# A change to a kernel

A Trainium2 kernel in raw Bass. Each change is traced through the code before it is run; then its result is given, and at the end why.

## The inputs

The reference program's inputs, by name, type and shape:

~~~text
L0_attn_hidden_states: float32 [8, 256, 128]
L0_attn_conv_w: float32 [128, 4]
L0_attn_Wq: float32 [128, 64]
L0_attn_Wk: float32 [128, 64]
L0_attn_Wv: float32 [128, 128]
L0_attn_Wb: float32 [128, 4]
L0_attn_Wg: float32 [128, 128]
L0_attn_norm_w: float32 [32]
L0_attn_Wo: float32 [128, 128]
L0_ffn_Wq: float32 [16, 64, 128]
L0_ffn_Wk: float32 [16, 64, 128]
L0_ffn_Wv: float32 [8, 64, 128]
L0_ffn_Ws: float32 [16, 8, 128]
L0_ffn_Wd: float32 [16, 8, 128]
L0_ffn_Wo: float32 [8, 128, 64]
~~~

## The kernel

This version passes the check below. Parts that the changes do not touch are left out, as marked.

~~~python
import concourse.bass as bass
from concourse import mybir
from contextlib import ExitStack
F32 = mybir.dt.float32
F32R = mybir.dt.float32r
ALU = mybir.AluOpType
ACT = mybir.ActivationFunctionType
X = mybir.AxisListType.X
B, L, C = 8, 256, 128
P = 128
NT = L // P
H, DH, E = 16, 64, 8
NQ, NL = 4, 32
DV1 = DH + 1
NPAIR = H * DH // P
HD, DK, DV, CH = 4, 16, 32, 64
DP = 32
LEVELS = 6
NEG_BIG = -3.0e38
CONSTS, POOL_STEPS, DVE_FFN, DVE_DELTA, MASKS = 14, 5, 21, 54, 5
EPS = 1e-5
SETUP_JOBS = [("Wg", 1), ("Wv", 0), ("Wqk0", 4), ("Wqk2", 5), ("Wqk1", 4), ("Wqk3", 5), ("Wo0", 4), ("Wo1", 5)]
BETWEEN = {0: ["v", "weights", "keep"], 1: ["xT", "aT"], 2: ["low", "gate", "pv0"], 3: [("qk", 0), "omix2"],
           4: [("qk", 2), "omix3"], 5: [("shift", 1), ("qk", 4)], 6: [("shift", 3), ("qk", 6)], 7: [("shift", 5), ("qk", 7), "vmix0"], 8: [("shift", 7)]}
AFTER = {2: [("top", 0), "omix0", "pv1", "omix1", ("top", 1), "sigmoids"], 3: [("top", 2), ("qk", 1)],
         4: [("shift", 0), ("top", 3), "mix", "res", ("qk", 3)],
         5: [("shift", 2), "pvT", ("qk", 5)], 6: [("shift", 4)],
         7: [("shift", 6), "vmix1", "stats"], 8: ["vmix2", "mT", "vmix3", "normalize"]}
STAGE_OF = {"weights": "output", "aT": "output", "res": "output", "keep": "attend", "v": "attend", "stats": "norm", "normalize": "norm"}
STAGE_OF.update({f"omix{j}": "output" for j in range(4)})
FFN_ORDER = []
for k in range(9):
    if k < 8:
        FFN_ORDER.append(("attend", ("scores", k)))
    FFN_ORDER += [(STAGE_OF.get(what, "front"), what) for what in BETWEEN.get(k, ())]
    if k:
        FFN_ORDER.append(("attend", ("values", k - 1)))
    FFN_ORDER += [(STAGE_OF.get(what, "front"), what) for what in AFTER.get(k, ())]
FFN_BANKS, side = {}, 0
for stage, what in FFN_ORDER:
    name, c = what if isinstance(what, tuple) else (what, None)
    if what == "mT":
        FFN_BANKS[what] = [("mT", 2)]
    elif what in ("xT", "gate", "pv0", "pv1", "res") or name == "qk" or name[1:4] == "mix":
        FFN_BANKS[what] = [(f"qk{c}" if name == "qk" else what, side)]
        side = 1 - side
# ... lines 47 to 52 left out
def ffn_jobs(stages):
    return [job for stage, what in FFN_ORDER if stage in stages for job in FFN_BANKS.get(what, ())]
INVERSE = [(w, k, t) for k in range(1, LEVELS)
           for w, t in ([("T", 0), ("T", 1), ("U", 0), ("V", 0), ("U", 1), ("V", 1)] if k < LEVELS - 1 else
                        [("T", 0), ("T", 1), ("V", 0), ("V", 1)])]
SCAN_AT = {0: ["S1"], 2: ["ws1"], 3: ["S2"], 4: ["ws2"], 6: ["S3"], 7: ["ws3"], 8: ["out"],
           9: ["square"], 13: ["gate"], 14: ["turn"], 16: ["residual"]}
FRONT_AT = {0: ["normalize"], 2: ["xT"], 3: ["conv3"], 4: ["conv2"], 5: ["conv1", "conv0"],
# ... lines 61 to 63 left out
DELTA_ORDER = [("scan", "start"), ("front", "stats")]
# ... lines 65 to 67 left out
DELTA_BANKS = {"S1": [("S1", 4)], "ws1": [("ws1", 5)], "S2": [("S2", 4)], "ws2": [("ws2", 5)], "S3": [("S3", 4)],
# ... lines 69 to 74 left out
def delta_jobs(stages, tag):
    return [(name + tag, b) for stage, step in DELTA_ORDER if stage in stages for name, b in DELTA_BANKS.get(step, ())]
def parts(order, marks):
    steps, taken, out = [what for _, what in order], set(), []
    for mark, extra in marks:
        part = set(steps[:steps.index(mark) + 1]) - taken
        taken |= part
        out.append((part, set(extra)))
    return out + [(set(steps) - taken, set())]
FIRST_INPUTS = {"xT", "low", "gate", "pv0", "pv1", ("top", 0), ("top", 1)}
CONVOLUTION = {"stats", "normalize", "xT", "conv3", "conv2", "conv1", "conv0", "silu"}
LAST_ATTENTION = parts(FFN_ORDER, [(("scores", 3), ["stats"]), (("scores", 4), ["normalize"]), (("values", 3), ["xT"]),
                                   (("scores", 5), ["conv3"]), (("values", 4), ["conv2"]), (("scores", 6), ["conv1", "conv0"]),
                                   (("scores", 7), ["silu"])])
LAST_MIX = parts(FFN_ORDER, [("omix0", ["proj", "norms"]), ("omix1", ["sigmoids0"]), ("omix2", ["sigmoids1"]), ("omix3", ["keys", "tq"])])
CONVOLVED = {what for _, what in DELTA_ORDER} - CONVOLUTION - set().union(*(extra for _, extra in LAST_MIX))
LAST_INVERSE = parts(DELTA_ORDER, [(INVERSE[0], ["stats"]), (INVERSE[1], ["normalize"]), (INVERSE[3], ["xT"]), (INVERSE[4], ["low", "gate"]),
                                   (INVERSE[7], ["pv0"]), (INVERSE[8], [("top", 0)]), (INVERSE[10], ["pv1", ("top", 1)]),
                                   (INVERSE[13], ["sigmoids"]), (INVERSE[14], [("top", 2)]), (INVERSE[16], [("top", 3)]),
                                   (INVERSE[19], ["mix"]), (INVERSE[21], ["pvT"])])
EARLY = set().union(*(extra for _, extra in LAST_INVERSE)) - {"stats", "normalize"}
EARLY_BANKS = [("xT", 6), ("gate", 7), ("pv0", 6), ("pv1", 7)]
LAST_SCAN = parts(DELTA_ORDER, [("S1", [("qk", 0)]), ("S2", [("qk", 1), ("shift", 0)]), ("S3", [("qk", 2), ("shift", 1)]),
                               ("ws3", [("qk", 3)]), ("out", [("shift", 2)]), ("square", [("shift", 3)]), ("gate", [("qk", 4)])])
FRONT_REST = {what for _, what in FFN_ORDER} - EARLY - set().union(*(extra for _, extra in LAST_SCAN))
class Chain:
    def __init__(self, eng, sem):
        self.eng, self.sem, self.base, self.i, self.per, self.n = eng, sem, 0, 0, 0, 0
    def loop(self, i, per):
        self.base, self.i, self.per, self.n = self.base + self.n, i, per, 0
    def end(self, times):
        assert self.n == self.per, self.n
        self.base, self.i, self.per, self.n = self.base + times * self.per, 0, 0, 0
    def link(self, ins):
        self.n += 1
        ins.then_inc(self.sem, 1)
        self.eng.wait_ge(self.sem, self.i * self.per + (self.base + self.n))
class Jobs:
    def __init__(self, jobs, base, times):
        self.base, self.per, self.at = dict(base), {b: 0 for b in range(8)}, {}
        for name, bank in jobs:
            self.at[name] = (bank, self.per[bank])
            self.per[bank] += 1
        self.end = {b: base[b] + times * self.per[b] for b in range(8)}
    def bank(self, name):
        return self.at[name][0]
    def before(self, name, i):
        bank, k = self.at[name]
        return i * self.per[bank] + (self.base[bank] + k)
    def done(self, name, i):
        bank, k = self.at[name]
        return i * self.per[bank] + (self.base[bank] + k + 1)
def build(nc, hid, conv_w, dWq, dWk, dWv, dWb, dWg, norm_w, dWo, fWq, fWk, fWv, fWs, fWd, fWo, out):
    with ExitStack() as ctx:
        def sb(name, shape, dt=F32):
            return ctx.enter_context(nc.sbuf_tensor(name, shape, dt))
        def sem(name):
            return ctx.enter_context(nc.semaphore(name))
        ident = sb("ident", [P, P])
        own16 = sb("own16", [P, 8])
        neg_half16 = sb("neg_half16", [P, NT * 2 * HD])
        tie = sb("tie", [P, E])
        self_f = sb("self_f", [P, H, P])
        sel = sb("sel", [P, H, P], F32R)
# ... lines 139 to 141 left out
        WgT = sb("WgT", [P, 2 * P])
        WoT = sb("WoT", [DH, E, P])
        x = sb("x", [P, B * NT, C])
        bdv = sb("bdv", [P, NL, 8, H])
        staged = bdv[:, :, :, :].rearrange("p l m h -> p (l m h)")
        wst = staged[:, 0:22 * C].rearrange("p (n c) -> p n c", c=C)
        wost = staged[:, 22 * C:22 * C + E * DH].rearrange("p (e d) -> p e d", d=DH)
        stat = sb("stat", [P, NT, 6])
        mv = sb("mv", [P, NT, 4])
# ... lines 151 to 166 left out
        sig = sb("sig", [P, NT, H, E])
        mix = sb("mix", [P, H, NT, E, 2])
        mixT = sb("mixT", [P, H, NL])
        pv = sb("pv", [P, NT, E, 2, DH])
        pvT = sb("pvT", [P, NL, DH])
        vm = sb("vm", [P, NL, DH])
        v = sb("v", [P, NT * H, DV1])
        negm = sb("negm", [P, NT, H])
        nmT = sb("nmT", [P, L], F32R)
        PT = sb("PT", [P, 4, NT, L])
        attn = sb("attn", [P, NT, H, DV1])
        rden = sb("rden", [P, NT * H])
        maskw = sb("maskw", [P, E, NT * H])
        maskT = sb("maskT", [P, E, NL])
        bdo = sb("bdo", [P, NL, 8, E])
        aT = sb("aT", [P, NL, DH])
        yT = sb("yT", [DH, NT, E, NQ, NL])
        convw = sb("convw", [P, 4])
        normw = sb("normw", [P, DV])
        dW = sb("dW", [P, 2 * HD * DK + 2 * HD * DV + HD])
        dWo_sb = sb("dWo_sb", [P, C])
        with nc.sbuf_tensor("qkh", [P, NPAIR, 2, L], F32R) as qkh, nc.sbuf_tensor("qkl", [P, NPAIR, 2, L], F32R) as qkl:
# ... lines 189 to 191 left out
        def over(tensor, at, *shape):
            n = 1
            for m in shape:
                n *= m
            names = "abcd"[:len(shape)]
            return tensor[:, at:at + n].rearrange(f"p ({' '.join(names)}) -> p {' '.join(names)}", **dict(zip(names, shape)))
# ... lines 198 to 210 left out
        TT = over(f_bdo, 0, NT, HD, P)
        WT = over(f_bdo, 1024, L)
        Uv = over(f_bdo, 1280, NT, P)
        U = over(f_bdo, 1536, NT, P)
        St = over(f_PT, 1536, 4, P)
        NPR = 2 * HD * DK + 2 * HD * DV + HD
# ... lines 217 to 224 left out
        hT = over(f_vm, 772, L)
        sqs = over(f_vm, 1028, NT, 2 * HD * DK)
        sg = over(f_vm, 1284, NT, HD * DV + HD)
        ss = over(f_vm, 1804, NT, 2 * HD)
        rn = over(f_vm, 1820, NT, 2 * HD)
        ms = over(f_vm, 1836, NT, HD)
        rr = over(f_vm, 1844, NT, HD)
        msc = over(f_vm, 1852, NT, HD)
        m3 = over(f_self, 0, 2, P)
        m0 = over(f_self, 384, P)
        mlev = over(f_self, 640, LEVELS - 1, P)
        mhead = over(f_self, 1280, P)
        bank = [ctx.enter_context(nc.psum_tensor(f"bank{b}", [P, 512], F32)) for b in range(8)]
        full = [sem(f"full{b}") for b in range(8)]
        free = [sem(f"free{b}") for b in range(8)]
        first_in = sem("first_in")
        hid_in = sem("hid_in")
        Wg_in = sem("Wg_in")
        Wv_in = sem("Wv_in")
        Wqk_in = sem("Wqk_in")
        Wo_in = sem("Wo_in")
        const_done = sem("const_done")
        wT_hi = sem("wT_hi")
        dve_step = sem("dve_step")
        pool_step = sem("pool_step")
        var_ready = sem("var_ready")
        rstd_ready = sem("rstd_ready")
        xn_ready = sem("xn_ready")
        xlo_ready = sem("xlo_ready")
        egate_ready = sem("egate_ready")
        mixT_ready = sem("mixT_ready")
        bdv_ready = sem("bdv_ready")
        pvT_ready = sem("pvT_ready")
        qkhi_ready = sem("qkhi_ready")
        v_ready = sem("v_ready")
        maskT_ready = sem("maskT_ready")
        bdo_ready = sem("bdo_ready")
        aT_ready = sem("aT_ready")
        masks_done = sem("masks_done")
        dw_in = sem("dw_in")
        sel_ready = sem("sel_ready")
        conv_ready = sem("conv_ready")
        hexp_ready = sem("hexp_ready")
# ... lines 268 to 277 left out
        stored = sem("stored")
        base = {b: 0 for b in range(8)}
        setup = Jobs(SETUP_JOBS, base, 1)
        def ffn_phase(base, early=()):
            phase = [Jobs([job for job in ffn_jobs(("front",)) if job[0] not in early], base, 1)]
            for stages, times in ((("attend", "front"), 1), (("attend", "front", "output"), B - 2), (("attend", "output"), 1), (("output",), 1)):
                phase.append(Jobs(ffn_jobs(stages), phase[-1].end, times))
            return phase
# ... lines 286 to 292 left out
        ffn.append(ffn_phase(delta[-1].end, [name for name, _ in EARLY_BANKS]))
        def layer(eng, ffn_turns, delta_turn, chain=None, setup_first=None, setup_rest=None, before_delta=None, before_first=None):
            def ffn_until_last(phase, turn):
                jobs = ffn[phase]
                turn(jobs[1], 0, 2, 1, 0, None)
                with eng.Fori(0, B - 3) as i:
                    if chain:
                        chain.loop(i, DVE_FFN)
                    turn(jobs[2], i, i + 3, i + 2, i + 1, i)
                if chain:
                    chain.end(B - 3)
                turn(jobs[2], B - 3, None, B - 1, B - 2, B - 3)
            turn = ffn_turns[0]
            turn(ffn[0][0], 0, 0, None, None, None)
            if setup_first:
                setup_first()
            turn(ffn[0][0], 0, None, 0, None, None, FIRST_INPUTS)
            if setup_rest:
                setup_rest()
            turn(ffn[0][0], 0, 1, 0, None, None, {what for _, what in FFN_ORDER} - FIRST_INPUTS)
            ffn_until_last(0, turn)
            if before_delta:
                before_delta()
            for ffn_part, front_part in LAST_ATTENTION:
                turn(ffn[0][3], 0, None, None, B - 1, B - 2, ffn_part)
                delta_turn(delta[0], 0, "", None, None, 0, 1, front_part)
            if before_first:
                before_first()
            for ffn_part, front_part in LAST_MIX:
                turn(ffn[0][4], 0, None, None, None, B - 1, ffn_part)
                delta_turn(delta[0], 0, "", None, None, 0, 1, front_part)
            delta_turn(delta[0], 0, "", None, None, 0, 1, CONVOLVED)
            delta_turn(delta[1], 0, "", 0, None, 1, 0)
            with eng.Fori(0, B // 2 - 1) as i:
                if chain:
                    chain.loop(i, DVE_DELTA)
                delta_turn(delta[2], i, "a", 2 * i + 1, 2 * i, 2 * i + 2, 1)
                delta_turn(delta[2], i, "b", 2 * i + 2, 2 * i + 1, 2 * i + 3, 0)
            if chain:
                chain.end(B // 2 - 1)
            turn = ffn_turns[1]
            for inverse_part, front_part in LAST_INVERSE:
                delta_turn(delta[3], 0, "", B - 1, B - 2, None, 1, inverse_part)
                turn(delta[3], 0, 0, 0, None, None, front_part)
            for scan_part, front_part in LAST_SCAN:
                delta_turn(delta[4], 0, "", None, B - 1, None, 0, scan_part)
                turn(ffn[1][0], 0, None, 0, None, None, front_part)
            turn(ffn[1][0], 0, 1, 0, None, None, FRONT_REST)
            ffn_until_last(1, turn)
            turn(ffn[1][3], 0, None, None, B - 1, B - 2)
            turn(ffn[1][4], 0, None, None, None, B - 1)
        CREDIT = {b: 0 if b < 2 else 1 for b in range(8)}
        def turn(eng, jobs, name, i):
            b = jobs.bank(name)
            n = jobs.before(name, i) + CREDIT[b]
            if isinstance(n, int) and n == 0:
                return
            eng.wait_ge(free[b], n)
        def filled(eng, jobs, name, i):
            eng.wait_ge(full[jobs.bank(name)], jobs.done(name, i))
        def moved(eng, jobs, name, i):
            b = jobs.bank(name)
            eng.wait_ge(free[b], jobs.done(name, i) + CREDIT[b])
        def all_moved(eng, jobs, names, i, but=None):
            last = {}
            for name in sorted(names, key=lambda name: jobs.at[name][1]):
                last[jobs.bank(name)] = name
            for b, name in last.items():
                if b != but:
                    moved(eng, jobs, name, i)
        def heads(h, part):
            return slice(DH * (h % 2), DH * (h % 2) + DH)
        block = ctx.enter_context(nc.Block())
        @block.sync
        def _(sp):
            sp.dma_start(x[:, 0:NT, :], hid[0:1].rearrange("b (n p) c -> p (b n) c", p=P)).then_inc(first_in, 16)
            sp.dma_start(wst[:, 0:8, :], fWq.rearrange("h d c -> (h d) c").rearrange("(n p) c -> p n c", p=P)).then_inc(Wqk_in, 16)
            sp.dma_start(wst[:, 8:16, :], fWk.rearrange("h d c -> (h d) c").rearrange("(n p) c -> p n c", p=P)).then_inc(Wqk_in, 16)
            sp.dma_start(wost[:, :, :], fWo.rearrange("e f d -> f e d")).then_inc(Wo_in, 16)
            sp.dma_start(x[:, NT:B * NT, :], hid[1:B].rearrange("b (n p) c -> p (b n) c", p=P)).then_inc(hid_in, 16)
            sp.dma_start(convw[:, :], conv_w).then_inc(dw_in, 16)
            sp.dma_start(normw[:, :], norm_w.unsqueeze(0).to_broadcast([P, DV])).then_inc(dw_in, 16)
            at = 0
            for w in (dWq, dWk, dWv, dWg, dWb):
                sp.dma_start(dW[:, at:at + w.shape[1]], w).then_inc(dw_in, 16)
                at += w.shape[1]
            sp.dma_start(dWo_sb[:, :], dWo).then_inc(dw_in, 16)
            cut = (B - 1) * NT
            moved(sp, ffn[1][3], "res", 0)
            sp.dma_start(out[0:B - 1].rearrange("b (n p) c -> p (b n) c", p=P), x[:, 0:cut, :]).then_inc(stored, 16)
            moved(sp, ffn[1][4], "res", 0)
            sp.dma_start(out[B - 1:B].rearrange("b (n p) c -> p (b n) c", p=P), x[:, cut:cut + NT, :]).then_inc(stored, 16)
            sp.wait_ge(stored, 2 * 16)
        @block.gpsimd
        def _(pool):
            step = Chain(pool, pool_step)
            pool.memset(neg_half16[:, :], -0.5).then_inc(const_done, 1)
            for e in range(E):
                pool.memset(tie[:, e:e + 1], float(E - e)).then_inc(const_done, 1)
            step.link(pool.memset(ident[:, :], 0.0))
            pool.affine_select(out=ident[:, :], in_=ident[:, :], compare_op=ALU.not_equal, fill=1.0,
                               base=0, pattern=[[-1, P]], channel_multiplier=1).then_inc(const_done, 1)
            step.link(pool.memset(own16[:, :], 1.0))
            step.link(pool.affine_select(out=own16[:, :], in_=own16[:, :], compare_op=ALU.is_ge, fill=0.0,
                                         base=0, pattern=[[-16, 8]], channel_multiplier=1))
            step.link(pool.affine_select(out=own16[:, :], in_=own16[:, :], compare_op=ALU.is_ge, fill=0.0,
                                         base=15, pattern=[[16, 8]], channel_multiplier=-1))
            step.link(pool.memset(self_f[:, :, :], 0.0))
            step.link(pool.affine_select(out=self_f[:, :, :], in_=self_f[:, :, :], compare_op=ALU.not_equal,
                                         fill=1.0, base=0, pattern=[[-1, H], [0, P]], channel_multiplier=1))
            pool.memset(mix[:, :, :, :, :], 0.0).then_inc(const_done, 1)
            pool.memset(pv[:, :, :, :, :], 0.0).then_inc(const_done, 1)
            pool.memset(v[:, :, DH:DV1], 1.0).then_inc(const_done, 1)
            pool.memset(nmT[:, :].bitcast(F32), 0.0).then_inc(const_done, 1)
            def masks():
                pool.wait_ge(sel_ready, 1)
                def keep(ap, base, pattern, channel, last=False):
                    ins = pool.affine_select(out=ap, in_=ap, compare_op=ALU.is_ge, fill=0.0, base=base, pattern=pattern,
                                             channel_multiplier=channel)
                    if last:
                        ins.then_inc(masks_done, 1)
                    else:
                        step.link(ins)
                step.link(pool.memset(m3[:, :, :], 1.0))
                step.link(pool.memset(m3[0:CH, :, CH:P], 0.0))
                keep(m3[:, 0, :], -1, [[1, P]], -1, True)
                keep(m3[:, 1, :], 0, [[1, P]], -1, True)
                step.link(pool.memset(mhead, 1.0))
                keep(mhead, 0, [[-DP, HD], [0, DV]], 1)
                keep(mhead, DP - 1, [[DP, HD], [0, DV]], -1, True)
                for k in range(1, LEVELS):
                    s, mask_k = 1 << k, mlev[:, k - 1, :]
                    halves = mask_k.rearrange("p (n two s) -> p n two s", two=2, s=s)
                    step.link(pool.memset(mask_k, 1.0))
                    step.link(pool.memset(halves[:, :, 1, :], 0.0))
                    keep(halves[:, :, 0, :], -s, [[-2 * s, P // (2 * s)], [0, s]], 1)
                    keep(halves[:, :, 0, :], 2 * s - 1, [[2 * s, P // (2 * s)], [0, s]], -1)
                step.link(pool.memset(m0, 0.0))
                odd = m0.rearrange("p (n two) -> p n two", two=2)[:, :, 1]
                step.link(pool.affine_select(out=odd, in_=odd, compare_op=ALU.not_equal, fill=1.0, base=0,
                                             pattern=[[-2, P // 2]], channel_multiplier=1))
                pool.wait_ge(const_done, CONSTS)
                pool.tensor_tensor(m0, ident[:, :], m0, ALU.subtract).then_inc(masks_done, 1)
                pool.tensor_tensor(mlev, ident[:, :].unsqueeze(1).to_broadcast([P, LEVELS - 1, P]), mlev, ALU.subtract).then_inc(masks_done, 1)
            def delta_turn(jobs, i, tag, inverse, scan, front, s, part=None):
                AA, XX = AA_of[1 - s], XX_of[1 - s]
                for stage, what in DELTA_ORDER:
                    if part is not None and what not in part:
                        continue
                    if stage == "front" and front is not None:
                        if what == "stats":
                            pool.wait_ge(var_ready, front + (B + 1))
                            pool.tensor_tensor(rstd[:, :], vare[:, :], neg_half16[:, 0:NT], ALU.pow).then_inc(rstd_ready, 1)
                        elif what == "norms":
                            pool.wait_ge(ss_ready, front + 1)
                            pool.tensor_tensor(rn[:, :, :], ss[:, :, :], neg_half16[:, :].rearrange("p (n g) -> p n g", n=NT),
                                               ALU.pow).then_inc(rn_ready, 1)
                    if stage == "scan" and scan is not None and what == "square":
                        pool.wait_ge(ms_ready, scan + 1)
                        pool.tensor_tensor(rr[:, :, :], ms[:, :, :], neg_half16[:, 0:NT * HD].rearrange("p (n g) -> p n g", n=NT),
                                           ALU.pow).then_inc(rr_ready, 1)
            def ffn_turn(phase):
                def turn_of(jobs, i, norm, front, attend, output, part=None):
                    for stage, what in FFN_ORDER:
                        if part is not None and what not in part:
                            continue
                        if norm is not None and what == "stats":
                            pool.wait_ge(var_ready, norm + (2 * phase * B + 1))
                            pool.tensor_tensor(rstd[:, :], vare[:, :], neg_half16[:, 0:NT], ALU.pow).then_inc(rstd_ready, 1)
                        elif stage == "front" and front is not None:
                            if what == "mix":
                                pool.wait_ge(mixT_ready, front + (phase * B + 1))
                                for j in range(0, NL, 8):
                                    pool.tensor_tensor(bdv[:, j:j + 8, :, :],
                                                       mixT[:, :, j:j + 8].rearrange("p h l -> p l h").unsqueeze(2).to_broadcast([P, 8, 8, H]),
                                                       own16[:, :].unsqueeze(1).unsqueeze(3).to_broadcast([P, 8, 8, H]),
                                                       ALU.mult).then_inc(bdv_ready, 1)
                        elif output is not None and what == "weights":
                            pool.wait_ge(maskT_ready, output + (phase * B + 1))
                            for j in range(0, NL, 8):
                                pool.tensor_tensor(bdo[:, j:j + 8, :, :],
                                                   maskT[:, :, j:j + 8].rearrange("p e l -> p l e").unsqueeze(2).to_broadcast([P, 8, 8, E]),
                                                   own16[:, :].unsqueeze(1).unsqueeze(3).to_broadcast([P, 8, 8, E]),
                                                   ALU.mult).then_inc(bdo_ready, 1)
                return turn_of
            layer(pool, (ffn_turn(0), ffn_turn(1)), delta_turn, setup_rest=masks)
        @block.vector
        def _(dve):
            step = Chain(dve, dve_step)
            for b in range(2, 8):
                dve.sem_inc(free[b], 1)
            def setup_first():
                dve.wait_ge(const_done, CONSTS)
            def setup_rest():
                dve.wait_ge(pool_step, POOL_STEPS)
                dve.tensor_copy(sel[:, :, :], self_f[:, :, :]).then_inc(sel_ready, 1)
                for n, j in enumerate((0, 2, 1, 3)):
                    b = setup.bank(f"Wqk{j}")
                    dve.wait_ge(wT_hi, n + 1)
                    dve.tensor_tensor(WTl[:, 4 * j:4 * j + 4, :], bank[b][:, :].rearrange("p (n c) -> p n c", c=P),
                                      WTh[:, 4 * j:4 * j + 4, :].bitcast(F32), ALU.subtract).then_inc(free[b], 1)
                dve.wait_ge(hid_in, 16)
            def layer_stats(i):
                for t in range(NT):
                    last = dve.bn_stats(stat[:, t, :], x[:, bass.ds(i * NT + t, 1), :].rearrange("p a c -> p (a c)"))
                step.link(last)
                dve.tensor_tensor(mv[:, :, 0], stat[:, :, 1], stat[:, :, 4], ALU.add)
                dve.tensor_tensor(mv[:, :, 1], stat[:, :, 1], stat[:, :, 4], ALU.subtract)
                step.link(dve.tensor_tensor(mv[:, :, 2], stat[:, :, 2], stat[:, :, 5], ALU.add))
                dve.tensor_scalar(mean[:, :], mv[:, :, 0], 0.5, None, ALU.mult)
                dve.scalar_tensor_tensor(mv[:, :, 3], mv[:, :, 1], 0.25, mv[:, :, 1], ALU.mult, ALU.mult)
                step.link(dve.tensor_scalar(mv[:, :, 2], mv[:, :, 2], 1.0 / C, EPS, ALU.mult, ALU.add))
                dve.tensor_tensor(vare[:, :], mv[:, :, 2], mv[:, :, 3], ALU.add).then_inc(var_ready, 1)
            def normalize(i, ln):
                dve.wait_ge(rstd_ready, ln + 1)
                for t in range(NT):
                    dve.tensor_scalar(xn[:, t, :], x[:, bass.ds(i * NT + t, 1), :].rearrange("p a c -> p (a c)"),
                                      mean[:, t:t + 1], rstd[:, t:t + 1], ALU.subtract, ALU.mult).then_inc(xn_ready, 1)
            def delta_turn(jobs, i, tag, inverse, scan, front, s, part=None):
                qk_w, v_w = 2 * HD * DK, HD * DV
                def heads_over(ap, width):
                    return ap.unsqueeze(3).to_broadcast([P, NT, HD, width])
                def by_head(ap, width):
                    return ap.rearrange("p n (h d) -> p n h d", d=width)
# ... lines 517 to 619 left out
                if inverse is not None and (part is None or "Uv" in part):
                    moved(dve, jobs, f"Uv{tag}", i)
            def ffn_turn(phase):
                def turn_of(jobs, i, norm, front, attend, output, part=None):
                    n = None if front is None else front + phase * B
                    def groups(ap):
                        return ap.unsqueeze(2).to_broadcast([P, 64, E])
                    ties = tie[:, :].unsqueeze(1).to_broadcast([P, 64, E])
                    def top_two(part):
                        if part == 0:
# ... lines 630 to 646 left out
                    def value_sigmoids():
                        dve.wait_ge(egate_ready, n + 1)
                        step.link(dve.tensor_scalar(sig[:, :, :, :], egate[:, :, :, :], 1.0, None, ALU.add))
                        step.link(dve.reciprocal(sig[:, :, :, :], sig[:, :, :, :]))
                    def value_mix():
                        step.link(dve.tensor_tensor(mix[:, :, :, :, 0].rearrange("p h n e -> p n h e"), mask[:, :, 0, :, :],
                                                    sig[:, :, :, :], ALU.mult))
                        dve.transpose(mixT[:, :, :], mix[:, :, :, :, :].rearrange("p h n e x -> p h (n e x)")).then_inc(mixT_ready, 1)
                    def values_turned():
                        all_moved(dve, jobs, ("pv0", "pv1"), i)
                        dve.transpose(pvT[:, :, :].rearrange("p l d -> p d l"),
                                      pv[:, :, :, :, :].rearrange("p n e x d -> p d (n e x)")).then_inc(pvT_ready, 1)
                    def low_part(c):
                        b = jobs.bank(f"qk{c}")
                        dve.wait_ge(qkhi_ready, NPAIR * n + (c + 1))
                        dve.tensor_tensor(qkl[:, c, :, :], bank[b][:, :].rearrange("p (a t) -> p a t", a=2),
                                          qkh[:, c, :, :].bitcast(F32), ALU.subtract).then_inc(free[b], 1)
                    def head_max(h):
                        b = jobs.bank(f"S{h}")
                        filled(dve, jobs, f"S{h}", i)
                        dve.tensor_reduce(negm[:, :, h], bank[b][:, :].rearrange("p (n j) -> p n j", n=NT),
                                          X, ALU.max, negate=True).then_inc(free[b], 1)
# ... lines 669 to 686 left out
                    def output_step(what):
# ... lines 688 to 693 left out
                        elif what == "aT":
                            dve.transpose(aT[:, :, :].rearrange("p l d -> p d l"),
                                          attn[:, :, :, 0:DH].rearrange("p n h d -> p d (n h)")).then_inc(aT_ready, 1)
                        elif what == "res":
                            xi = x[:, bass.ds(output * NT, NT), :]
# ... lines 699 to 701 left out
                    for stage, what in FFN_ORDER:
# ... lines 703 to 714 left out
                        elif attend is not None and what == "v":
                            dve.transpose(v[:, :, 0:DH].rearrange("p g d -> p d g"),
                                          vm[:, :, :].rearrange("p l d -> p d l")).then_inc(v_ready, 1)
                    if front is not None and (part is None or "vmix3" in part):
# ... lines 719 to 723 left out
            def past_zeros():
                dve.wait_ge(masks_done, MASKS)
                dve.wait_ge(dw_in, 8 * 16)
            def more_zeros():
                for qkp in qkp_of:
                    step.link(dve.memset(qkp[:, :, :, :, DK:DP], 0.0))
                step.link(dve.memset(St[:, 0, :], 0.0))
            dve.wait_ge(first_in, 16)
            layer(dve, (ffn_turn(0), ffn_turn(1)), delta_turn, step, setup_first, setup_rest, past_zeros, more_zeros)
        @block.scalar
        def _(act):
            act.dma_start(wst[:, 20, :], fWs.rearrange("h e c -> (h e) c")).then_inc(Wg_in, 16)
            act.dma_start(wst[:, 21, :], fWd.rearrange("h e c -> (h e) c")).then_inc(Wg_in, 16)
            act.dma_start(wst[:, 16:20, :], fWv.rearrange("h d c -> (h d) c").rearrange("(n p) c -> p n c", p=P)).then_inc(Wv_in, 16)
            def setup_first():
                filled(act, setup, "Wg", 0)
                act.activation(WgT[:, :], bank[1][:, 0:2 * P], ACT.Copy).then_inc(free[1], 1)
                filled(act, setup, "Wv", 0)
                act.activation(WvT[:, :], bank[0][:, :], ACT.Copy).then_inc(free[0], 1)
            def setup_rest():
                for j in (0, 2, 1, 3):
                    filled(act, setup, f"Wqk{j}", 0)
                    act.activation(WTh[:, 4 * j:4 * j + 4, :], bank[setup.bank(f"Wqk{j}")][:, :].rearrange("p (n c) -> p n c", c=P),
                                   ACT.Copy).then_inc(wT_hi, 1)
                for j in range(2):
                    b = setup.bank(f"Wo{j}")
                    filled(act, setup, f"Wo{j}", 0)
                    act.activation(WoT[:, 4 * j:4 * j + 4, :], bank[b][0:DH, :].rearrange("p (n c) -> p n c", c=P),
                                   ACT.Copy).then_inc(free[b], 1)
            def ffn_turn(phase):
                def turn_of(jobs, i, norm, front, attend, output, part=None):
                    def read(name):
                        filled(act, jobs, name, i)
                        return bank[jobs.bank(name)]
                    def freeing(name):
                        return free[jobs.bank(name)]
                    def probabilities(h):
                        o = read(f"ST{h}")
                        if h >= 4:
                            filled(act, jobs, f"at{h // 2 - 2}", i)
                        act.activation(PT[:, h % 4, :, :], o[:, :].rearrange("p (n t) -> p n t", n=NT),
                                       ACT.Exp, scale=DH ** -0.5).then_inc(freeing(f"ST{h}"), 1)
                    def attn_out(g):
                        act.activation(attn[:, :, 2 * g:2 * g + 2, :].rearrange("p n h d -> p h n d"),
                                       read(f"at{g}")[:, 0:4 * DV1].rearrange("p (h n d) -> p h n d", h=2, n=NT),
                                       ACT.Copy).then_inc(freeing(f"at{g}"), 1)
                    def high_part(c):
                        act.activation(qkh[:, c, :, :], read(f"qk{c}")[:, :].rearrange("p (a t) -> p a t", a=2),
                                       ACT.Copy).then_inc(qkhi_ready, 1)
                    def expert_values(t):
                        act.activation(pv[:, t, :, 0, :], read(f"pv{t}")[:, :].rearrange("p (e d) -> p e d", d=DH),
                                       ACT.Copy).then_inc(freeing(f"pv{t}"), 1)
                    def front_step(what):
                        name, c = what if isinstance(what, tuple) else (what, None)
# ... lines 778 to 790 left out
                        elif name[0:4] == "vmix":
                            j = int(name[4])
                            act.activation(vm[:, 8 * j:8 * j + 8, :], read(name)[:, :].rearrange("p (l d) -> p l d", d=DH),
                                           ACT.Copy).then_inc(freeing(name), 1)
                        elif what == "mT":
                            act.activation(nmT[0:H, :], read("mT")[0:H, 0:L], ACT.Copy).then_inc(freeing("mT"), 1)
                    for stage, what in FFN_ORDER:
                        if part is not None and what not in part:
# ... lines 799 to 810 left out
                        elif output is not None and name[0:4] == "omix":
                            j = int(name[4])
                            act.activation(yT[:, :, :, :, 8 * j:8 * j + 8].rearrange("p n e q l -> p q (n e) l"),
                                           read(name)[0:DH, :].rearrange("p (l q c) -> p q c l", q=NQ, c=NT * E),
                                           ACT.Copy).then_inc(freeing(name), 1)
                return turn_of
            def delta_turn(jobs, i, tag, inverse, scan, front, s, part=None):
                XX, qkT = XX_of[s], qkT_of[1 - s]
                def out_of(job):
                    filled(act, jobs, job + tag, i)
                    return bank[jobs.bank(job + tag)]
                def freeing(job):
                    return free[jobs.bank(job + tag)]
                for stage, what in DELTA_ORDER:
                    if part is not None and what not in part:
                        continue
                    if stage == "inverse" and inverse is not None:
                        if what[0] in ("U", "V") and what != "Uv":
                            (w, k, t), job = what, f"{what[0]}{what[1]}{what[2]}"
                            act.activation(XX[:, HD * t:HD * t + HD, 0 if w == "U" else 1, :],
                                           out_of(job)[:, :].rearrange("p (h t) -> p h t", h=HD), ACT.Copy).then_inc(freeing(job), 1)
                        elif what == "WT":
                            act.activation(WT[:, :], out_of("WT")[:, 0:L], ACT.Copy).then_inc(freeing("WT"), 1)
                        elif what == "Uv":
                            act.activation(Uv[:, :, :].rearrange("p n m -> p (n m)"), out_of("Uv")[:, 0:L], ACT.Copy).then_inc(freeing("Uv"), 1)
                    elif stage == "scan" and scan is not None:
                        if what == "out":
                            for t in range(NT):
                                act.activation(o_sb[:, t, :], out_of(f"o{t}")[:, 0:P], ACT.Copy).then_inc(freeing(f"o{t}"), 1)
                        elif what == "turn":
                            act.activation(yT_d[:, :], out_of("yT")[:, 0:L], ACT.Copy).then_inc(freeing("yT"), 1)
                    elif stage == "front" and front is not None:
                        if what == "xT":
                            act.activation(xpad[:, 3:3 + L], out_of("xT")[:, 0:L], ACT.Copy).then_inc(freeing("xT"), 1)
                        elif what == "conv0":
                            act.wait_ge(conv_ready, front + 1)
                            act.activation(hexp[:, :], hacc[:, :], ACT.Exp, scale=-1.0).then_inc(hexp_ready, 1)
                        elif what == "proj":
                            for t in range(NT):
                                act.activation(pr[:, t, :], out_of(f"proj{t}")[:, 0:NPR], ACT.Copy).then_inc(freeing(f"proj{t}"), 1)
                            moved(act, jobs, f"proj0{tag}", i)
                            moved(act, jobs, f"proj1{tag}", i)
                            act.activation(sg[:, :, :], pr[:, :, NPR - HD * DV - HD:NPR], ACT.Exp, scale=-1.0).then_inc(gexp_ready, 1)
                        elif what == "tq":
                            for t in range(NT):
                                act.activation(qkT[:, t, :, :].rearrange("p w t -> p (w t)"), out_of(f"tq{t}")[:, 0:3 * P],
                                               ACT.Copy).then_inc(freeing(f"tq{t}"), 1)
            layer(act, (ffn_turn(0), ffn_turn(1)), delta_turn, None, setup_first, setup_rest)
        @block.tensor
        def _(pe):
            pe.wait_ge(const_done, CONSTS)
            def weights_turned(job, source, at, n, rows=P):
                turn(pe, setup, job, 0)
                b = setup.bank(job)
                for k in range(n):
                    last = pe.transpose(bank[b][0:rows, P * k:P * k + P], source[:, at + k, :], ident[:, :])
                last.then_inc(full[b], 1)
            def setup_first():
                pe.wait_ge(Wg_in, 2 * 16)
                weights_turned("Wg", wst, 20, 2)
                pe.wait_ge(Wv_in, 16)
                weights_turned("Wv", wst, 16, 4)
            def setup_rest():
                pe.wait_ge(Wqk_in, 2 * 16)
                for j in (0, 2, 1, 3):
                    weights_turned(f"Wqk{j}", wst, 4 * j, 4)
                pe.wait_ge(Wo_in, 16)
                for j in range(2):
                    weights_turned(f"Wo{j}", wost, 4 * j, 4, DH)
                moved(pe, setup, "Wqk1", 0)
                moved(pe, setup, "Wqk3", 0)
            def ffn_turn(phase):
                def turn_of(jobs, i, norm, front, attend, output, part=None):
                    def out_of(name):
                        turn(pe, jobs, name, i)
                        return bank[jobs.bank(name)]
                    def done(last, name):
                        last.then_inc(full[jobs.bank(name)], 1)
                    def inputs_turned():
                        o = out_of("xT")
                        pe.wait_ge(xn_ready, 2 * front + (4 * phase * B + 2))
                        for t in range(NT):
                            last = pe.transpose(o[:, P * t:P * t + P], xn[:, t, :], ident[:, :])
                        done(last, "xT")
                    def gates():
                        moved(pe, jobs, "xT", i)
                        o = out_of("gate")
                        for t in range(NT):
                            last = pe.matmul(o[:, 2 * P * t:2 * P * t + 2 * P], xT[:, P * t:P * t + P], WgT[:, :], start=True, stop=True)
                        done(last, "gate")
                    def expert_values(t):
                        o = out_of(f"pv{t}")
                        done(pe.matmul(o[:, :], xT[:, P * t:P * t + P], WvT[:, :], start=True, stop=True), f"pv{t}")
                    def project(c):
                        o = out_of(f"qk{c}")
                        for a in range(2):
                            w, oa = NPAIR * a + c, o[:, L * a:L * a + L]
                            pe.matmul(oa, WTh[:, w, :], xTh[:, :], start=True, stop=False)
                            pe.matmul(oa, WTh[:, w, :], xTl[:, :], start=False, stop=False)
                            last = pe.matmul(oa, WTl[:, w, :], xTh[:, :], start=False, stop=True)
                        done(last, f"qk{c}")
                    def shift_scores(h):
                        o, r, c = out_of(f"S{h}"), heads(h, 0), h // 2
                        for t in range(NT):
                            last = pe.matmul(o[:, L * t:L * t + L], qkh[r, c, 0, P * t:P * t + P], qkh[r, c, 1, :], start=True, stop=True)
                        done(last, f"S{h}")
                    def scores(h):
                        o, r, c = out_of(f"ST{h}"), heads(h, 0), h // 2
                        for t in range(NT):
                            ot, tj = o[:, L * t:L * t + L], slice(P * t, P * t + P)
                            pe.matmul(ot, qkh[r, c, 1, tj], qkh[r, c, 0, :], start=True, stop=False)
                            pe.matmul(ot, qkh[r, c, 1, tj], qkl[r, c, 0, :], start=False, stop=False)
                            pe.matmul(ot, qkl[r, c, 1, tj], qkh[r, c, 0, :], start=False, stop=False)
                            last = pe.matmul(ot, sel[:, h, :], nmT[:, :], start=False, stop=True)
                        done(last, f"ST{h}")
                    def attended(h):
                        g = h // 2
                        o = out_of(f"at{g}") if h % 2 == 0 else bank[jobs.bank(f"at{g}")]
                        moved(pe, jobs, f"ST{h}", i)
                        for t in range(NT):
                            ot = o[:, (2 * (h % 2) + t) * DV1:(2 * (h % 2) + t + 1) * DV1]
                            for tj in range(NT):
                                last = pe.matmul(ot, PT[:, h % 4, tj, P * t:P * t + P], v[:, H * tj + h, :],
                                                 start=(tj == 0), stop=(tj == NT - 1))
                        if h % 2:
                            done(last, f"at{g}")
                    def front_step(what):
# ... lines 938 to 952 left out
                        elif name[0:4] == "vmix":
# ... lines 954 to 958 left out
                            for k in range(8):
                                last = pe.matmul(o[:, DH * k:DH * k + DH], bdv[:, 8 * j + k, :, :].rearrange("p m h -> p (m h)"),
                                                 pvT[:, 8 * j + k, :], start=True, stop=True)
                            done(last, name)
# ... lines 963 to 968 left out
                    def output_step(what):
                        if what[0:4] == "omix":
# ... lines 971 to 975 left out
                            for k in range(8):
                                last = pe.matmul(o[0:DH, DH * k:DH * k + DH], aT[:, 8 * j + k, :],
                                                 bdo[:, 8 * j + k, :, :].rearrange("p m e -> p (m e)"), start=True, stop=True)
                            done(last, what)
# ... lines 980 to 1006 left out
                return turn_of
            def delta_turn(jobs, i, tag, inverse, scan, front, s, part=None):
                def out_of(job):
                    turn(pe, jobs, job + tag, i)
                    return bank[jobs.bank(job + tag)]
                def done(last, job):
                    last.then_inc(full[jobs.bank(job + tag)], 1)
                def wait_moved(job):
                    moved(pe, jobs, job + tag, i)
# ... lines 1016 to 1125 left out
_INS = ["L0_attn_hidden_states", "L0_attn_conv_w", "L0_attn_Wq", "L0_attn_Wk", "L0_attn_Wv", "L0_attn_Wb", "L0_attn_Wg",
        "L0_attn_norm_w", "L0_attn_Wo", "L0_ffn_Wq", "L0_ffn_Wk", "L0_ffn_Wv", "L0_ffn_Ws", "L0_ffn_Wd", "L0_ffn_Wo"]
def kernel(**inputs):
# ... lines 1129 to 1133 left out
    for name in _INS:
        a = np.ascontiguousarray(inputs[name])
        arrays[name] = a
        args.append(nc.dram_tensor(name, a.shape, mybir.dt.from_np(a.dtype), kind="ExternalInput").ap())
    args.append(nc.dram_tensor("out", (B, L, C), F32, kind="ExternalOutput").ap())
# ... lines 1139 to 1142 left out
~~~

## The check

Each version is built for the chip and then run in the instruction-level simulator with its race detector on. The run must end, and the outputs must be finite and agree with the reference within bounds. A version can fail by a data race, a semaphore race, a deadlock, NaN or inf, wrong values, a read of memory that it has not written, or a refusal by the build. The simulator fills memory that was never written with NaN and refuses most reads of bytes that still belong to an earlier tile. The race detector takes semaphore waits and drains, with what follows from them, as order. Queue order serves between TensorE's matmuls and transposes, except in the row-tile case below; on another engine it does not order a compute instruction's write after an earlier compute instruction's read, whatever the distance. It also counts as data races, when nothing orders them, two engines on one PSUM bank and 32-partition quadrant, reads included; two matmuls from different row tiles of one tiling mode into one bank and quadrant; and two Pool instructions in which different Q7 cores both read or both write the same 16 partitions, the cores being counted from each operand's start partition. A wait on an engine's compute instruction covers its earlier compute instructions. Most reads of SBUF or PSUM bytes last written under another tensor's name are refused, padding included.

## Change 1, to the kernel above

~~~diff
--- before.py
+++ after.py
@@ -17,7 +17,7 @@
 DP = 32
 LEVELS = 6
 NEG_BIG = -3.0e38
-CONSTS, POOL_STEPS, DVE_FFN, DVE_DELTA, MASKS = 14, 5, 21, 54, 5
+CONSTS, POOL_STEPS, DVE_FFN, DVE_DELTA, MASKS = 13, 5, 21, 54, 5
 EPS = 1e-5
 SETUP_JOBS = [("Wg", 1), ("Wv", 0), ("Wqk0", 4), ("Wqk2", 5), ("Wqk1", 4), ("Wqk3", 5), ("Wo0", 4), ("Wo1", 5)]
 BETWEEN = {0: ["v", "weights", "keep"], 1: ["xT", "aT"], 2: ["low", "gate", "pv0"], 3: [("qk", 0), "omix2"],
@@ -243,6 +243,7 @@
         Wv_in = sem("Wv_in")
         Wqk_in = sem("Wqk_in")
         Wo_in = sem("Wo_in")
+        ident_ready = sem("ident_ready")
         const_done = sem("const_done")
         wT_hi = sem("wT_hi")
         dve_step = sem("dve_step")
@@ -387,25 +388,27 @@
         def _(pool):
             step = Chain(pool, pool_step)
             pool.memset(neg_half16[:, :], -0.5).then_inc(const_done, 1)
-            for e in range(E):
-                pool.memset(tie[:, e:e + 1], float(E - e)).then_inc(const_done, 1)
             step.link(pool.memset(ident[:, :], 0.0))
             pool.affine_select(out=ident[:, :], in_=ident[:, :], compare_op=ALU.not_equal, fill=1.0,
-                               base=0, pattern=[[-1, P]], channel_multiplier=1).then_inc(const_done, 1)
-            step.link(pool.memset(own16[:, :], 1.0))
-            step.link(pool.affine_select(out=own16[:, :], in_=own16[:, :], compare_op=ALU.is_ge, fill=0.0,
-                                         base=0, pattern=[[-16, 8]], channel_multiplier=1))
-            step.link(pool.affine_select(out=own16[:, :], in_=own16[:, :], compare_op=ALU.is_ge, fill=0.0,
-                                         base=15, pattern=[[16, 8]], channel_multiplier=-1))
-            step.link(pool.memset(self_f[:, :, :], 0.0))
-            step.link(pool.affine_select(out=self_f[:, :, :], in_=self_f[:, :, :], compare_op=ALU.not_equal,
-                                         fill=1.0, base=0, pattern=[[-1, H], [0, P]], channel_multiplier=1))
-            pool.memset(mix[:, :, :, :, :], 0.0).then_inc(const_done, 1)
-            pool.memset(pv[:, :, :, :, :], 0.0).then_inc(const_done, 1)
-            pool.memset(v[:, :, DH:DV1], 1.0).then_inc(const_done, 1)
-            pool.memset(nmT[:, :].bitcast(F32), 0.0).then_inc(const_done, 1)
+                               base=0, pattern=[[-1, P]], channel_multiplier=1).then_inc(ident_ready, 1)
+            def constants():
+                for e in range(E):
+                    pool.memset(tie[:, e:e + 1], float(E - e)).then_inc(const_done, 1)
+                pool.memset(pv[:, :, :, :, :], 0.0).then_inc(const_done, 1)
+                pool.memset(mix[:, :, :, :, :], 0.0).then_inc(const_done, 1)
+                pool.memset(v[:, :, DH:DV1], 1.0).then_inc(const_done, 1)
+                pool.memset(nmT[:, :].bitcast(F32), 0.0).then_inc(const_done, 1)
+                step.link(pool.memset(own16[:, :], 1.0))
+                step.link(pool.affine_select(out=own16[:, :], in_=own16[:, :], compare_op=ALU.is_ge, fill=0.0,
+                                             base=0, pattern=[[-16, 8]], channel_multiplier=1))
+                step.link(pool.affine_select(out=own16[:, :], in_=own16[:, :], compare_op=ALU.is_ge, fill=0.0,
+                                             base=15, pattern=[[16, 8]], channel_multiplier=-1))
+                step.link(pool.memset(self_f[:, :, :], 0.0))
+                step.link(pool.affine_select(out=self_f[:, :, :], in_=self_f[:, :, :], compare_op=ALU.not_equal,
+                                             fill=1.0, base=0, pattern=[[-1, H], [0, P]], channel_multiplier=1))
             def masks():
                 pool.wait_ge(sel_ready, 1)
+                pool.wait_ge(ident_ready, 1)
                 def keep(ap, base, pattern, channel, last=False):
                     ins = pool.affine_select(out=ap, in_=ap, compare_op=ALU.is_ge, fill=0.0, base=base, pattern=pattern,
                                              channel_multiplier=channel)
@@ -431,7 +434,6 @@
                 odd = m0.rearrange("p (n two) -> p n two", two=2)[:, :, 1]
                 step.link(pool.affine_select(out=odd, in_=odd, compare_op=ALU.not_equal, fill=1.0, base=0,
                                              pattern=[[-2, P // 2]], channel_multiplier=1))
-                pool.wait_ge(const_done, CONSTS)
                 pool.tensor_tensor(m0, ident[:, :], m0, ALU.subtract).then_inc(masks_done, 1)
                 pool.tensor_tensor(mlev, ident[:, :].unsqueeze(1).to_broadcast([P, LEVELS - 1, P]), mlev, ALU.subtract).then_inc(masks_done, 1)
             def delta_turn(jobs, i, tag, inverse, scan, front, s, part=None):
@@ -475,7 +477,7 @@
                                                    own16[:, :].unsqueeze(1).unsqueeze(3).to_broadcast([P, 8, 8, E]),
                                                    ALU.mult).then_inc(bdo_ready, 1)
                 return turn_of
-            layer(pool, (ffn_turn(0), ffn_turn(1)), delta_turn, setup_rest=masks)
+            layer(pool, (ffn_turn(0), ffn_turn(1)), delta_turn, setup_first=constants, setup_rest=masks)
         @block.vector
         def _(dve):
             step = Chain(dve, dve_step)
@@ -483,6 +485,7 @@
                 dve.sem_inc(free[b], 1)
             def setup_first():
                 dve.wait_ge(const_done, CONSTS)
+                dve.wait_ge(ident_ready, 1)
             def setup_rest():
                 dve.wait_ge(pool_step, POOL_STEPS)
                 dve.tensor_copy(sel[:, :, :], self_f[:, :, :]).then_inc(sel_ready, 1)
@@ -858,7 +861,7 @@
             layer(act, (ffn_turn(0), ffn_turn(1)), delta_turn, None, setup_first, setup_rest)
         @block.tensor
         def _(pe):
-            pe.wait_ge(const_done, CONSTS)
+            pe.wait_ge(ident_ready, 1)
             def weights_turned(job, source, at, n, rows=P):
                 turn(pe, setup, job, 0)
                 b = setup.bank(job)
@@ -870,6 +873,7 @@
                 weights_turned("Wg", wst, 20, 2)
                 pe.wait_ge(Wv_in, 16)
                 weights_turned("Wv", wst, 16, 4)
+                pe.wait_ge(const_done, CONSTS)
             def setup_rest():
                 pe.wait_ge(Wqk_in, 2 * 16)
                 for j in (0, 2, 1, 3):
~~~

### Trace

1. The diff, hunk by hunk.
 - `CONSTS` goes from 14 to 13; `POOL_STEPS` stays 5.
 - A new semaphore `ident_ready` is allocated.
 - Pool prologue: only `neg_half16` and `ident` stay at the top, and the `ident` select now increments `ident_ready`. The `tie`, `pv`, `mix`, `v`, `nmT`, `own16` and `self_f` writes move into `constants()`. The four memsets counted on `const_done` now come before the `own16` and `self_f` chain.
 - `masks()` gains `pool.wait_ge(ident_ready, 1)` and loses `pool.wait_ge(const_done, CONSTS)`.
 - Pool's `layer` call gets `setup_first=constants`.
 - Vector `setup_first` gains a wait on `ident_ready`.
 - The tensor engine's opening wait becomes `ident_ready` 1, and its wait on `const_done` moves to the end of its `setup_first`.

2. Count of `const_done`. Increments: `neg_half16` 1, `tie` 8, then `pv`, `mix`, `v`, `nmT` 4. The sum is 13, equal to the new `CONSTS`. Before the change the `ident` select made it 14. `ident_ready` gets exactly one increment and every waiter asks for 1. Both counts can be reached and neither can be met early by a different set of increments.

3. Does moving the constants behind the first turn close a cycle? In `layer`, each engine runs `turn(ffn[0][0], 0, 0, None, None, None)` and then `setup_first`. In that turn Pool waits for `var_ready` 1, computes `rstd` and increments `rstd_ready`. The vector engine reaches `layer_stats(0)` after `first_in` alone, so `var_ready` arrives without any constant. Its `normalize` waits for `rstd_ready` 1, which Pool gives before entering `constants()`. The vector engine then waits for `const_done` 13, to which Pool gets next. The links in `constants()` wait only on Pool's own `pool_step`. No cycle appears.

4. The first `rstd` on Pool reads `neg_half16`. Its memset precedes `step.link(pool.memset(ident[:, :], 0.0))`, whose wait for `pool_step` 1 covers earlier Pool instructions. The Trainium skill's GPSIMD page warns that consecutive Pool instructions are no barrier between Q7 cores; here a real wait stands between write and read.

5. `ident` readers. The tensor engine waits for `ident_ready` 1 before any transpose. `masks()` waits for it before `tensor_tensor(m0, ident...)`, so removing the `const_done` wait there leaves that read covered. The vector engine waits for it too.

6. Does the tensor engine start too early for anything else? Between its opening and the new `const_done` wait it does "Wg" into bank 1 and "Wv" into bank 0, reading `wst` and `ident`. Credits of banks 0 and 1 are 0, and `before` is 0, so `turn` returns without a wait, as before. Neither job reads a moved constant. The scalar engine copies those banks to `WgT` and `WvT`, again no moved constant.

7. Writers that overwrite memset buffers. The scalar engine writes `pv[:, t, :, 0, :]` in `expert_values` only after `filled` on `pv0` or `pv1`; those matmuls are issued in the second turn, after the tensor engine's `const_done` 13. `nmT[0:H, :]` follows "mT", later still. The vector engine writes `mix` and `v` after its own `const_done` 13. The `pv`, `mix`, `v` and `nmT` memsets all lie within the 13, so these are ordered.

8. The `pool_step` numbers, by hand. Links on Pool's chain in issue order:
 - 1: `memset(ident)`
 - 2: `memset(own16)`
 - 3: first select on `own16`
 - 4: second select on `own16`
 - 5: `memset(self_f)`
 - 6: `affine_select` on `self_f`

 So six links precede `masks()`, while `POOL_STEPS` is 5. The vector engine does:
 `dve.wait_ge(pool_step, POOL_STEPS)` and then `dve.tensor_copy(sel[:, :, :], self_f[:, :, :]).then_inc(sel_ready, 1)`.
 The value 5 shows that the zero fill of `self_f` is complete and says nothing about the select that writes the ones.

9. Why did 5 suffice before? Link 6 made Pool wait for `pool_step` 6 before it went on to the `mix`, `pv`, `v` and `nmT` memsets. The vector engine's `const_done` 14 needed all four, so it implied link 6. The real cover of the select was `const_done`, and the disagreement between 5 and 6 was harmless.

10. What covers it now? In `constants()` all 13 increments of `const_done` come from instructions issued before link 2. Reaching 13 therefore implies nothing about `own16` or `self_f`. The `ident_ready` increment is earlier still. The vector engine can pass `const_done` 13, `ident_ready` 1 and `pool_step` 5 while link 6 is still reading and writing `self_f`.

11. Could another path order link 6 before the copy? Between the vector engine's `setup_first` and `setup_rest` lies the turn with `FIRST_INPUTS`. Pool's part of it does nothing: `norm` is None, "mix" is not in `FIRST_INPUTS`, and `output` is None. After link 6 Pool enters `masks()`, whose first instruction is `pool.wait_ge(sel_ready, 1)`, and `sel_ready` comes from the very copy in question. So no Pool increment other than `pool_step` 6 itself can carry the completion of link 6 before the copy. Vector waits on `free` there trace back to the tensor engine, which waited only for `const_done` 13. Parts of `top_two` and `turn_of` are left out; the printed lines show no wait on `pool_step` for 6.

12. Which accesses collide? `affine_select` writes all of `self_f` ([P, H, P]) in place on Pool, while `tensor_copy` on the vector engine reads the same bytes. Different engines have no queue order between them. On a late schedule the copy may find finished values, but a detector that counts only waits and drains, with what follows from them, still sees an unordered write and read.

13. Is the wait itself a semaphore race? All `pool_step` increments come from Pool, each followed by a wait, so value 5 is always met by link 5. The wait is well defined and merely one short. The `own16` readers are Pool's own `mix` and `weights` steps, behind later links. The `masks()` writes over the `self_f` area follow `sel_ready` and link 6.

14. Weighing. The counts, the `ident` split, the moved tensor-engine wait and the start-up order all close. What remains is the `self_f` select at `pool_step` 6 against the `sel` copy that waits for 5, unordered on every schedule. The possible wrong values in `sel` rank behind it, because they depend on timing. The forecast is that the race detector reports a data race on `self_f` between the Pool select and the vector copy.

Verdict before the run: it fails with a data race (chance of passing: 3 in 100).

### Result

The version failed with a data race.

~~~text
RaceCondition: Single-core race (core 0)
READ(self_f) without proper synchronization with prior op WRITE(self_f) which is Pool instruction #26, but this READ is only synchronized with Pool instructions through #25.
Prior Instruction I-100 :  PL TensorScalarAffineSelect out=[dt.float32@self_f_set:[[2048, 128], [1, 2048]]] in=[R[Pool_val_1065353216_101], dt.float32@self_f_set:[[2048, 128], [1, 2048]]] base=0 pattern=[[-1, 16], [0, 128]] channel_multiplier=1 compare_op=AluOpType.not_equal fill_value=nan  update:S[pool_step]++1
Current Instruction I-372 : DVE TensorCopy wait:S[pool_step]>=5 out=[dt.float32r@sel_set:[[2048, 128], [1, 2048]]] in=[dt.float32@self_f_set:[[2048, 128], [1, 2048]]]  update:S[sel_ready]++1
~~~

## Trying a fix

Steps 8 to 11 found this fault. Pool instruction #26 is link 6, the `self_f` `affine_select`. The vector `TensorCopy` waits for `pool_step` 5, so is ordered through #25 only. With `const_done` no longer covering link 6, `POOL_STEPS` must count it; the other moved constants have waits.

~~~diff
--- before.py
+++ after.py
@@ -18,5 +18,5 @@
 LEVELS = 6
 NEG_BIG = -3.0e38
-CONSTS, POOL_STEPS, DVE_FFN, DVE_DELTA, MASKS = 13, 5, 21, 54, 5
+CONSTS, POOL_STEPS, DVE_FFN, DVE_DELTA, MASKS = 13, 6, 21, 54, 5
 EPS = 1e-5
 SETUP_JOBS = [("Wg", 1), ("Wv", 0), ("Wqk0", 4), ("Wqk2", 5), ("Wqk1", 4), ("Wqk3", 5), ("Wo0", 4), ("Wo1", 5)]
~~~

The copy into `sel` now waits for the sixth link, which is the select itself, so the reported read is ordered. Pool reaches that link before it waits for `sel_ready`, so no cycle arises, and no chain count changes. The remaining risk is a left-out line that relied on the former full `const_done` wait or uses `POOL_STEPS` differently. The printed readers and writers are covered, so a pass is likely. Chance of passing: 93 in 100.

The patched version passed the check.

The run confirms that waiting for the sixth link orders the `sel` copy after the select, and that the check finds no further fault; the patched version was not run on a chip. The patch cures the fault and adds only the order that the read needs. It gives up the copy's overlap with the select and no part of the change. The printed lines show no other place to mend.

## Why change 1 failed

A wait for a count on one engine's chain proves the links up to that count and nothing later. Before the change, Pool had to pass its own wait at link 6 before it issued the last four `const_done` memsets, so the vector engine's wait for all 14 covered the select as well.

The overview page of the Trainium skill says that engines run in parallel and that unsynchronised access to the same memory is a real hazard. A chip could copy zeros or a half-made selector into `sel`, on an early schedule; other work lies between the two, so timing may hide it (not run).

The trace in hindsight. The forecast was right. Steps 8 and 10 decided it.

Two wordings are false. Step 10 places all 13 increments in `constants()`; the one of `neg_half16` is issued in the prologue, which is also before link 2. Step 11 says that the tensor engine "waited only for `const_done` 13". It also waits for `ident_ready` 1, the weight loads and `xn_ready`, among others; none of these carries link 6, so the finding stands.

Steps 3 and 7 lean partly on lines left out of the engines' turns without saying so; step 11 names the left-out lines for its own doubt. The message settles that doubt: no unseen wait covered the select. The patched version's pass fits the steps' count of six links.

To carry over. When producers counted on one semaphore are moved ahead of a chain in the same queue, recount what each remaining wait on that chain proves, since a threshold that is too low may have been covered by the later producers' count.
